# A change to a kernel

A Trainium2 kernel in raw Bass. Each change is traced through the code before it is run; then its result is given, and at the end why.

## The inputs

The reference program's inputs, by name, type and shape:

~~~text
x: float32 [8, 512, 512]
ctx_1024: float32 [8, 120, 512]
g_xattn: float32 [1]
g_ffn: float32 [1]
L0_xattn_Wq: float32 [512, 512]
L0_xattn_bq: float32 [512]
L0_xattn_Wk: float32 [512, 512]
L0_xattn_bk: float32 [512]
L0_xattn_Wv: float32 [512, 512]
L0_xattn_bv: float32 [512]
L0_xattn_We: float32 [8, 512, 512]
L0_xattn_be: float32 [8, 512]
L0_xattn_Wo: float32 [512, 512]
L0_xattn_bo: float32 [512]
L0_ffn_w_gate: float32 [512, 8]
L0_ffn_w_expert: float32 [512, 512]
L0_ffn_b_expert: float32 [512]
~~~

## The kernel

This version passes the check below. Parts that the changes do not touch are left out, as marked.

~~~python
from contextlib import ExitStack
import concourse.bass as bass
from concourse import mybir
F32 = mybir.dt.float32
F32R = mybir.dt.float32r
F16 = mybir.dt.float16
BF16 = mybir.dt.bfloat16
U32 = mybir.dt.uint32
ALU = mybir.AluOpType
ACT = mybir.ActivationFunctionType
AX = mybir.AxisListType
P = 128
B, S, D = 8, 512, 512
SK = 120
H, DK = 16, 32
NE = 8
CAP = 100
NT = S // P
NK = D // P
HJ = P // DK
HALF = B // 2
QK_SCALE = 16.0
V_SCALE = 16.0
ATTN_SCALE = 4.0
RDEN_SCALE = 64.0
# ... lines 26 to 31 stand in the diff
STACK = 3 * DK + 1
NW = 4
ACT_STACKS = ((2, 0), (2, 1))
STACK_DMAS = 3 * HJ - len(ACT_STACKS)
FAR = 1.0e6
def build(nc, x, ctx, g_xattn, g_ffn, Wq, bq, Wk, bk, Wv, bv, We, be, Wo, bo, w_gate, w_expert, b_expert, out):
# ... lines 38 to 42 left out
    with ExitStack() as st:
        def sb(name, shape, dt):
            return st.enter_context(nc.sbuf_tensor(name, shape, dt))
        def sem(name):
            return st.enter_context(nc.semaphore(name))
        xb = sb("xb", [P, NX, NT, D], F32)
# ... lines 49 to 56 left out
        mix_bias = sb("mix_bias", [P, D], F32)
        ident = sb("ident", [P, P], F32)
# ... lines 59 to 67 left out
        wog = sb("wog", [P, NK, 2 * NE], F32)
        cb_col = sb("cb_col", [P, 1], F32)
        route_hi = sb("route_hi", [P, 2, NK, DK], F16)
        route_lo = sb("route_lo", [P, 2, NK, DK], F16)
        part_x = sb("part_x", [P, 2, S], F32)
        partT = sb("partT", [P, S], F32)
        pos_half = sb("pos_half", [P, NT], F32)
        std1 = sb("std1", [P, 3, NT], F32)
        bias_rows = sb("bias_rows", [3 * NK, P], F32)
        bias_cols = sb("bias_cols", [P, 3 * NK], F32)
        bias_unit = sb("bias_unit", [P, 3 * NK], F32)
# ... lines 79 to 84 stand in the diff
        token_iota = sb("token_iota", [P, NT], F32)
        rank8 = sb("rank8", [P, NT, NE], F32)
        table = sb("table", [CAP, NW, NE], F32)
        b_bc = sb("b_bc", [P, D], F32)
# ... lines 89 to 92 left out
        rstd = sb("rstd", [P, 4, NT], F32)
        x0_shift = sb("x0_shift", [P, NT], F32)
        with ExitStack() as pro:
            def pb(name, shape, dt):
# ... lines 97 to 106 stand in the diff
        attn_hi = sb("attn_hi", [P, NK, S], F16)
        attn_lo = sb("attn_lo", [P, NK, S], F16)
        rden = sb("rden", [P, S], F32)
        rden_hi = sb("rden_hi", [P, S], F16)
        rden_both = sb("rden_both", [P, S], F16)
        xn_hi = sb("xn_hi", [P, NK, NT, P], F16)
        xn_lo = sb("xn_lo", [P, NK, NT, P], F16)
# ... lines 114 to 119 left out
        xn = sb("xn", [P, NT, D], F32)
        xnT_hi = sb("xnT_hi", [P, NK, S], F16)
        xnT_lo = sb("xnT_lo", [P, NK, S], F16)
# ... lines 123 to 151 left out
        ps = st.enter_context(nc.psum_tensor("ps", [P, 8, 512], F32))
        quad = ps[:, 0:4, :]
        num_b, den_b, g0_b, g1_b = (ps[:, i, :] for i in range(4, 8))
        pair_b = (g1_b, g0_b)
        s_const = sem("s_const")
        s_bqk = sem("s_bqk")
        s_gates = sem("s_gates")
        s_set = sem("s_set")
        s_setv = sem("s_setv")
        s_tanh = sem("s_tanh")
        s_wt = {n: [sem(f"s_{n}{i}") for i in range(NK)] for n in ("wkT", "wvT", "wqT", "woT")}
        s_raw = [sem(f"s_raw{i}") for i in range(5)]
        s_ctx = [sem(f"s_ctx{i}") for i in range(B)]
        s_pt = sem("s_pt")
        s_pa = sem("s_pa")
        s_pv = sem("s_pv")
        s_ws = sem("s_ws")
# ... lines 169 to 171 left out
        s_mv1 = sem("s_mv1")
        s_ve1 = sem("s_ve1")
# ... lines 174 to 179 stand in the diff
        s_xlo = sem("s_xlo")
        s_q = sem("s_q")
# ... lines 182 to 215 left out
        s_mgh = sem("s_mgh")
        s_mgl = sem("s_mgl")
# ... lines 218 to 256 left out
        SET, SETV, N_CONST = 13, 23, 3 + NK
        units, made, late = [], {}, []
        def unit(name, pe, needs=(), act=None, dve=None):
            n_act = sum(u["act"] is not None for u in units) + (act is not None)
            n_dve = sum(u["dve"] is not None for u in units) + (dve is not None)
# ... lines 262 to 268 stand in the diff
            units.append(dict(pe=pe, needs=list(needs), free=before, bank=ps[:, bank, :], bank_no=bank,
                              act=act, dve=dve, done=done))
            made[name] = done
        def needs_of(*names):
            return [w for n in names for w in made[n]]
        def copy_evac(i, dst, view):
# ... lines 275 to 277 left out
        def pair_evac(hi, lo, view, scale):
            return dict(act=lambda e, b: e.activation(hi, view(b), ACT.Copy, scale=scale),
                        dve=lambda e, b: e.scalar_tensor_tensor(out=lo, in0=view(b), scalar=scale,
                                                                in1=hi, op0=ALU.mult, op1=ALU.subtract))
        def turn(src_of, n, cols, rows):
            def pe(e, b):
                for i in range(n):
                    ins = e.transpose(b[0:rows, i * cols:(i + 1) * cols], src_of(i), ident[0:cols, 0:cols])
                return ins
            return pe
        consts = [(s_set, 2)]
# ... lines 289 to 301 left out
        def weight_units(name, whole=None, pair=None, scale=1.0):
            for i in range(NK):
                pe = turn(lambda k, i=i: slots[slot_of[name]][:, i, k * P:(k + 1) * P], NK, P, P)
                cols = slice(i * P, (i + 1) * P)
                view = lambda b: b.rearrange("p (k s) -> p k s", k=NK)
                if pair is None:
                    evac = copy_evac(i, whole[:, :, cols], view)
                else:
                    evac = pair_evac(pair[0][:, :, cols], pair[1][:, :, cols], view, scale)
                unit((name, i), pe, consts + [(s_wt[name][i], 16)], **evac)
        def products3(e, out_, a, b):
            steps = [(k, pa, pb_) for k in range(NK) for pa, pb_ in ((0, 0), (0, 1), (1, 0))]
# ... lines 314 to 319 left out
                def pe(e, b, g=g):
                    return products3(e, b[:, 0:HALF * SK],
                                     lambda p, k: (wkT_hi, wkT_lo)[p][:, k, g * P:(g + 1) * P],
                                     lambda p, k: (ctxT_hi, ctxT_lo)[p][:, k, lo_b * SK:hi_b * SK])
# ... lines 324 to 332 left out
        def v_unit(b_):
            def pe(e, b):
                return products3(e, b[0:SK, :], lambda p, k: (ctxT_hi, ctxT_lo)[p][:, k, b_ * SK:(b_ + 1) * SK],
                                 lambda p, k: (mixT_hi, mixT_lo)[p][:, k, :])
            unit(("v", b_), pe,
                 needs_of(*[("wvT", k) for k in range(NK)], ("ctxT", b_)) + [(s_const, 16 * N_CONST)],
                 dve=lambda e, b: e.scalar_tensor_tensor(out=v_all[:, b_, :], in0=b[0:SK, :], scalar=1.0 / V_SCALE,
                                                          in1=bv_bc[:, :], op0=ALU.mult, op1=ALU.add))
        def be_unit():
            def col(e, b):
                for k in range(NK):
# ... lines 344 to 351 stand in the diff
                    ins = e.matmul(b[:, 0:NE], ones_col[:, 0:1].to_broadcast([P, P]), wg[:, k, :],
                                   start=(k == 0), stop=(k == NK - 1))
                return ins
            unit("wg_mean", mean, [(s_const, 16 * N_CONST), (s_set, 4)],
# ... lines 356 to 359 left out
            def pe(e, b):
                for o in range(NK):
                    for n in range(NK):
                        ins = e.matmul(b[:, o * NE:(o + 1) * NE], slots[slot_of["woT"]][:, n, o * P:(o + 1) * P],
                                       wgc[:, n, NE:2 * NE], start=(n == 0), stop=(n == NK - 1))
                return ins
# ... lines 366 to 368 left out
        def gate_bias_unit():
            def pe(e, b):
                for o in range(NK):
                    e.matmul(b[0:2 * NE, 0:1], wog[:, o, :], be_col[:, o:o + 1], start=(o == 0), stop=False)
                for n in range(NK):
                    ins = e.matmul(b[0:2 * NE, 0:1], wgc[:, n, :], bias_cols[:, 2 * NK + n:2 * NK + n + 1],
                                   start=False, stop=(n == NK - 1))
                return ins
# ... lines 377 to 401 stand in the diff
        k_units(0)
        for b_ in range(HALF, B):
            ctx_unit(b_)
# ... lines 405 to 411 stand in the diff
        gate_out_unit()
        v_unit(1)
# ... lines 414 to 424 stand in the diff
        last_turn = {n: 1 + max(i for i, u in enumerate(units) if u["done"] == made[(n, NK - 1)])
                     for n in ("wkT", "wvT", "wqT", "woT")}
        last_turn["woT"] = 1 + max(i for i, u in enumerate(units) if u["done"] == made["wog"])
        CTX_TURNED = 1 + max(i for i, u in enumerate(units) if u["done"] == made[("ctxT", B - 1)])
        last_k = {h: made[("k", h, NK - 1)] for h in range(2)}
# ... lines 430 to 436 left out
        def ok(b):
            return 0 <= b < B
# ... lines 439 to 460 left out
                e.wait_ge(s_x2l, i + 1)
        def places_bank(b):
# ... lines 463 to 469 stand in the diff
        @block.sync
        def _(e):
            def load(dst, src, s):
                e.dma_start(dst, src).then_inc(s, 16)
# ... lines 474 to 494 left out
            load_tiles("woT", Wo)
            load(xb[:, 0, :, :], x_rows[0], s_x[0])
            for ex in range(NE):
# ... lines 498 to 500 left out
                if before:
                    n = before[-1]
                    if n in last_turn:
                        e.wait_ge(s_pt, last_turn[n])
                    else:
                        e.wait_ge(s_ws, max(1, int(n[2:])))
                load(slots[slot], w_view(We[ex]), s_raw[slot])
                if ex == 2:
                    load(xb[:, 1, :, :], x_rows[1], s_x[1])
            e.wait_ge(s_pt, last_turn["woT"])
            load(xb[:, 2, :, :], x_rows[2], s_x[2])
# ... lines 512 to 521 stand in the diff
                    slot = (r + 1) % 2
                    e.wait_ge(s_sc, 4 * max(0, r))
                    load(k_stack[0:3 * DK, slot, :, :], k_scratch[r + 1], s_ks[slot])
# ... lines 525 to 527 left out
                if 0 <= r <= B - 3:
# ... lines 529 to 531 left out
                    else:
                        e.wait_ge(s_ws, NE - 1)
# ... lines 534 to 557 left out
        def _(e):
            def mm(out_, a, b, start=True, stop=True, **kw):
                return e.matmul(out_, a, b, start=start, stop=stop, **kw)
            def prepare(_, i):
                u = units[i]
                for s_, n in u["needs"] + u["free"]:
                    e.wait_ge(s_, n)
                u["pe"](e, u["bank"]).then_inc(s_pt, 1)
# ... lines 566 to 568 left out
            def parts3(bank, a_hi, a_lo, b_hi, b_lo, hi_wait=None, lo_wait=None, steps_of=slice(None)):
                steps = [(a_hi(k), b(k), hi_wait, k) for k in range(NK) for b in (b_hi, b_lo)]
                steps += [(a_lo(k), b_hi(k), lo_wait, k) for k in range(NK)]
                for i, (a, b, wait, k) in list(enumerate(steps))[steps_of]:
                    if wait:
                        e.wait_ge(wait[0], wait[1] + k + 1)
                    ins = mm(bank, a, b, start=(i == 0), stop=(i == len(steps) - 1))
# ... lines 576 to 582 stand in the diff
                    e.wait_ge(s_rsh, 16 * (b + 1))
                    e.wait_ge(s_ks[b % 2], 16 * (b // 2 + 1))
                    e.wait_ge(s_mx, 4 * b + 4)
# ... lines 586 to 591 left out
            def weight_sums(b, g):
# ... lines 593 to 598 left out
                for j in range(HJ):
                    row = slice(j * DK, (j + 1) * DK)
# ... lines 601 to 603 left out
            def value_sums(b, g):
                if g:
                    e.wait_ge(s_num, 4 * b + g)
                for j in range(HJ):
                    row = slice(j * DK, (j + 1) * DK)
                    col = g * P + j * DK
                    ins = mm(num_b[row, :], v_all[:, b, col:col + DK], probs[:, g % 2, j, :])
                ins.then_inc(s_val, 1)
            def values(b, g):
                weight_sums(b, g)
# ... lines 614 to 627 stand in the diff
                tail_bank_free(e, "x2", t)
                for k in range(NK):
                    ins = e.transpose(tail_bank("x2", t)[:, k * P:(k + 1) * P], xn[:, t, k * P:(k + 1) * P],
                                      ident[:, :])
                ins.then_inc(s_x2t, 1)
            def route3(bank, part, hi, lo):
                for i, (w, a) in enumerate(((route_hi, hi), (route_lo, hi), (route_hi, lo))):
                    for k in range(NK):
# ... lines 636 to 643 stand in the diff
                    e.wait_ge(s_route, 2)
                elif b == 1:
                    e.wait_ge(s_qhi, 4)
                    e.wait_ge(s_qlo, 4)
                route3(g0_b, 0, xnT_hi, xnT_lo).then_inc(s_px, 1)
# ... lines 649 to 658 left out
            def q_steps(b, g, steps_of):
                col = slice(g * P, (g + 1) * P)
                return parts3(pair_b[g % 2], lambda k: wqT_hi[:, k, col], lambda k: wqT_lo[:, k, col],
                              lambda k: xnT_hi[:, k, :], lambda k: xnT_lo[:, k, :], steps_of=steps_of)
            def q_begin(b, g):
# ... lines 664 to 671 stand in the diff
                        e.wait_ge(s_tab, b - 2)
                elif g == 1:
                    e.wait_ge(s_pxe, b + 1)
                    if b == 1:
                        e.wait_ge(s_mgh, 1)
                        e.wait_ge(s_mgl, 1)
# ... lines 678 to 683 left out
            def q_end(b, g):
                q_steps(b, g, slice(6, 3 * NK)).then_inc(s_q, 1)
# ... lines 686 to 688 left out
            def max_scores(b, g):
# ... lines 690 to 694 left out
                for t in range(NT):
                    for j in range(HJ):
                        row = slice(j * DK, (j + 1) * DK)
                        ins = mm(quad[:, j, t * SK:(t + 1) * SK], q_hi[row, g, t * P:(t + 1) * P], k_hi[row, b, g, :])
                ins.then_inc(s_ms, 1)
            def spread_rden(b, g):
                bank = (den_b, num_b)[g % 2]
# ... lines 702 to 707 left out
                mm(bank, head_sel[:, g, :], rden_both[:, :]).then_inc(s_bc, 1)
# ... lines 709 to 728 left out
            def mix_low(b, t):
                mix_steps(b, t, slice(2 * NK, 3 * NK)).then_inc(s_mix, 1)
# ... lines 731 to 737 left out
            def places(b, _):
# ... lines 739 to 747 left out
                bank = places_bank(b)[:, 0:NT * NE]
# ... lines 749 to 751 left out
            def table_rows(b, _):
# ... lines 753 to 760 left out
                for t in range(NT):
                    ins = mm(table_bank(b)[0:CAP, 0:NW * NE], place_hot[:, t, :],
                             entry[:, t, :, :].rearrange("p w e -> p (w e)"), start=(t == 0), stop=(t == NT - 1))
                ins.then_inc(s_tb, 1)
            def late_unit(i):
                return prepare, 1, N_FIRST + i
# ... lines 767 to 773 stand in the diff
                (values, 0, 1), (route_x, 1, 0), (scores, 0, 3), (gate_mix, 0, 0), (q_tile, 1, 0),
                (values, 0, 2), (places, -1, 0), (max_scores, 1, 0), (values, 0, 3),
# ... lines 776 to 789 left out
            def expert3(bank, hi, lo):
                steps = [(hi(k), b(k)) for k in range(NK) for b in (lambda k: wqT_hi[:, k, :], lambda k: wqT_lo[:, k, :])]
# ... lines 792 to 795 left out
            def row_product(_, x_):
# ... lines 797 to 805 left out
                expert3(quad[:, x_ % 4, :], lambda k: xnT_hi[:, k, tok], lambda k: xnT_lo[:, k, tok]).then_inc(s_tmm, 1)
# ... lines 807 to 826 left out
        def _(e):
            def act(out_, in_, func=ACT.Copy, **kw):
                return e.activation(out_, in_, func, **kw)
            def store_k(half):
                for s_, n in last_k[half]:
                    e.wait_ge(s_, n)
                for part, src in enumerate((k_hi, k_hi, k_lo)):
                    for j in range(HJ):
                        bs = slice(half * HALF, (half + 1) * HALF)
                        e.dma_start(k_scratch[bs, part * DK:(part + 1) * DK, j, :].rearrange("b d s -> d b s"),
                                    src[j * DK:(j + 1) * DK, bs, :, :].rearrange("d b g s -> d b (g s)")
                                    ).then_inc(s_kst, 16)
            def prepare(_, i):
                u = units[i]
# ... lines 841 to 871 stand in the diff
                act(rden_hi[:, :], rden[:, :], scale=hi_sign[:, 0:1]).then_inc(s_rhi, 1)
            def shift_row(b, _):
                e.wait_ge(s_mt, b + 1)
                e.wait_ge(s_rsh, 16 * b)
                act(shift[:, :], den_b[0:H, :], scale=1.0 / SHIFT_UNIT).then_inc(s_sh, 1)
# ... lines 877 to 881 left out
            def exp(b, g):
                if b == 0 and g == 0:
                    e.wait_ge(s_ws, NE - 1)
                e.wait_ge(s_sc, 4 * b + g + 1)
                e.wait_ge(s_val, max(0, 4 * b + g - 1))
                act(probs[:, g % 2, :, :], quad[0:SK, :, :], ACT.Exp,
                    scale=1.0 / (QK_SCALE * QK_SCALE * float(DK) ** 0.5)).then_inc(s_ex, 1)
            def q_high(b, g):
# ... lines 890 to 892 left out
                act(q_hi[:, g, :], pair_b[g % 2], ACT.Identity, bias=bias_cols[:, g:g + 1]).then_inc(s_qhi, 1)
            def stack_q(b, i):
# ... lines 895 to 899 left out
            def value_out(b, g):
# ... lines 901 to 903 left out
                act(attn[:, g, :], num_b, scale=1.0 / RDEN_SCALE).then_inc(s_num, 1)
            def route_x_out(b, _):
                e.wait_ge(s_px, b + 1)
                e.wait_ge(s_pte, max(0, b - 1))
                act(part_x[:, b % 2, :], g0_b).then_inc(s_pxe, 1)
# ... lines 909 to 911 left out
            def expert_high(b, _):
                if b == B - 1:
                    e.wait_ge(s_we, 16)
                    e.wait_ge(s_q, 4 * B)
                    act(wqT_hi[:, :, :], xb[:, B % NX, :, :], scale=FFN_SCALE).then_inc(s_wehi, 1)
# ... lines 917 to 924 stand in the diff
                if x_ >= 4:
                    e.wait_ge(s_tt, x_ - 3)
                act(row_n[:, x_ % 4, :], rows[:, x_, :], ACT.Identity, scale=table[:, 3, x_:x_ + 1],
                    bias=row_shift[:, x_:x_ + 1]).then_inc(s_txn, 1)
            def row_high(_, x_):
# ... lines 930 to 935 left out
                act(xnT_hi[:, :, (x_ % 4) * P:(x_ % 4) * P + CAP],
                    tail_bank("row", x_).rearrange("p (k s) -> p k s", k=NK)[:, :, 0:CAP]).then_inc(s_thi, 1)
            def x2_high(b, t):
                e.wait_ge(s_x2t, t + 1)
                e.wait_ge(s_rq, 16 * STACK_DMAS * B)
                e.wait_ge(s_ms, 4 * B)
                act(q_hi[:, :, t * P:(t + 1) * P],
# ... lines 943 to 951 stand in the diff
                (route_x_out, 1, 0), (exp, 0, 3), (gate_mix_high, 0, 0), (q_high, 1, 0), (x_hi, 2, 2), (x_hi, 2, 3),
                (value_out, 0, 2), (value_out, 0, 3), (gate_exp, -1, 0),
                (q_high, 1, 1), (rden_high, 0, 0), (q_high, 1, 2), (attn_high, 0, 0), (attn_high, 0, 1),
                (attn_high, 0, 2), (attn_high, 0, 3), (q_high, 1, 3),
                (stack_q, 1, 0), (stack_q, 1, 1), (expert_high, 1, 0), (shift_row, 1, 0), (exp, 1, 0),
# ... lines 957 to 968 left out
        def _(e):
            e.memset(wgc[:, :, :], 0.0).then_inc(s_setv, 1)
            e.memset(den_sel[:, :, :], 0.0).then_inc(s_setv, 1)
            e.wait_ge(s_setv, 2)
            for g in range(NK):
                e.memset(den_sel[:, g, g::NK], 1.0 / (ATTN_SCALE * RDEN_SCALE)).then_inc(s_setv, 1)
            e.wait_ge(s_set, 2)
            for g in range(NK):
                e.tensor_tensor(head_sel[:, g, :].rearrange("p (j d) -> p j d", d=DK),
                                ident[:, g::DK].unsqueeze(2).to_broadcast([P, HJ, DK]),
                                ident[:, NK + g::DK].unsqueeze(2).to_broadcast([P, HJ, DK]),
                                ALU.add).then_inc(s_setv, 1)
            e.tensor_reduce(low_row[:, :], ident[:, :].rearrange("p (m o g) -> p o m g", o=2, g=NK)[:, 1, :, :],
                            AX.XY, ALU.add).then_inc(s_setv, 1)
            e.wait_ge(s_setv, 11)
            e.tensor_scalar(hi_sign[:, :], low_row[:, :], 2.0, -1.0, ALU.mult, ALU.add).then_inc(s_setv, 1)
            e.tensor_reduce(gate_sum[:, :], ident[:, :].rearrange("p (k c) -> p c k", k=NK)[:, 0:2 * NE, :],
                            AX.X, ALU.add).then_inc(s_setv, 1)
            e.wait_ge(s_setv, 13)
            for half, unit_of in enumerate((1.0 / GATE_SCALE, 1.0 / (ATTN_SCALE * MIX_SCALE))):
                cols = slice(half * NE, (half + 1) * NE)
                e.tensor_scalar(gate_sum[:, cols], gate_sum[:, cols], unit_of, None, ALU.mult).then_inc(s_setv, 1)
            for part in (route_hi, route_lo):
                e.memset(part[:, :, :, :], 0.0).then_inc(s_setv, 1)
            e.memset(cb_col[:, :], 0.0).then_inc(s_setv, 1)
            e.memset(wog[:, :, :], 0.0).then_inc(s_setv, 1)
            e.memset(bias_unit[:, 0:2 * NK], QK_SCALE).then_inc(s_setv, 1)
            e.memset(bias_unit[:, 2 * NK:3 * NK], 1.0).then_inc(s_setv, 1)
            e.wait_ge(s_setv, SETV - 2)
            def stats1(b, t):
# ... lines 999 to 1001 left out
                e.bn_stats(bn_raw[:, 0, t, :], xb[:, b % NX, t, :]).then_inc(s_bn1, 1)
# ... lines 1003 to 1006 left out
            def prepare(_, i):
                u = units[i]
                if u["dve"] is not None:
                    e.wait_ge(s_pt, i + 1)
                    if u["act"] is not None:
                        e.wait_ge(*u["done"][0])
                    u["dve"](e, u["bank"]).then_inc(s_pv, 1)
# ... lines 1014 to 1026 stand in the diff
                prepare(0, i)
                if units[i]["done"] == made["wg_mean"]:
                    e.wait_ge(*made["wg_mean"][0])
                    e.tensor_scalar(route_hi[:, 0, :, 0:NE], wgc[:, :, NE:2 * NE], GATE_SCALE, None,
                                    ALU.mult).then_inc(s_route, 1)
                    e.wait_ge(s_route, 1)
                    e.scalar_tensor_tensor(out=route_lo[:, 0, :, 0:NE], in0=wgc[:, :, NE:2 * NE], scalar=GATE_SCALE,
                                           in1=route_hi[:, 0, :, 0:NE], op0=ALU.mult,
                                           op1=ALU.subtract).then_inc(s_route, 1)
                if units[i]["done"] == made[("woT", NK - 1)]:
# ... lines 1037 to 1052 stand in the diff
                e.tensor_scalar(cb_col[0:2 * NE, :], cb_col[0:2 * NE, :], tanh_g[0:2 * NE, 0:1], ATTN_SCALE * MIX_SCALE,
                                ALU.mult, ALU.mult).then_inc(s_setv, 1)
            def reciprocal(b, _):
# ... lines 1056 to 1059 left out
            def rden_low(b, _):
                e.wait_ge(s_rhi, b + 1)
                e.wait_ge(s_rec, b + 1)
                e.scalar_tensor_tensor(out=rden_both[:, :], in0=rden[:, :], scalar=low_row[:, 0:1],
                                       in1=rden_hi[:, :], op0=ALU.mult, op1=ALU.subtract).then_inc(s_rlo, 1)
            def divide(b, g):
                e.wait_ge(s_bc, 4 * b + g + 1)
                e.tensor_tensor(attn[:, g, :], (den_b, num_b)[g % 2], attn[:, g, :], ALU.mult).then_inc(s_at, 1)
            def x1_tile(b, t):
                e.wait_ge(s_mix, 4 * b + t + 1)
                e.wait_ge(s_xbias, b + 1)
                row = xb[:, b % NX, t, :]
                e.scalar_tensor_tensor(out=row, in0=pair_b[t % 2], scalar=1.0 / (ATTN_SCALE * MIX_SCALE), in1=row,
                                       op0=ALU.mult, op1=ALU.add).then_inc(s_x1, 1)
            def stats2(b, t):
                e.wait_ge(s_x1, 4 * b + t + 1)
                e.wait_ge(s_mv2, 4 * b)
                e.bn_stats(bn_raw[:, 1, t, :], xb[:, b % NX, t, :]).then_inc(s_bn2, 1)
# ... lines 1078 to 1083 left out
            def moment2(b, t):
                e.wait_ge(s_bn2, 4 * b + t + 1)
                e.bn_aggr(mv[:, 2 + b % 2, t, :], bn_raw[:, 1, t, :]).then_inc(s_mv2, 1)
# ... lines 1087 to 1093 stand in the diff
                e.wait_ge(s_qhi, 4 * b + g + 1)
                e.scalar_tensor_tensor(out=q_lo[:, g, :], in0=pair_b[g % 2], scalar=bias_cols[:, g:g + 1],
                                       in1=q_hi[:, g, :], op0=ALU.add, op1=ALU.subtract).then_inc(s_qlo, 1)
            def maxima(b, g):
# ... lines 1098 to 1101 left out
            steps = [0]
            def link(ins):
                steps[0] += 1
                ins.then_inc(s_g, 1)
                e.wait_ge(s_g, steps[0])
            def wide(a):
                return a.unsqueeze(2).to_broadcast([P, NT, NE])
            def route_sum(b, _):
                e.wait_ge(s_setv, SETV)
# ... lines 1111 to 1113 left out
                e.scalar_tensor_tensor(out=partT[:, :], in0=num_b, scalar=cb_col[:, 0:1], in1=part_x[:, b % 2, :],
                                       op0=ALU.add, op1=ALU.add).then_inc(s_pte, 1)
            def logit_sum(b, _):
# ... lines 1117 to 1120 left out
                e.tensor_tensor(l_raw[:, :, :], l_raw[:, :, :], lg[:, :, 1, :], ALU.add).then_inc(s_lraw, 1)
            def logit_gap(b, _):
# ... lines 1123 to 1126 left out
                e.tensor_tensor(l_sub[:, :, :], l_dif[:, :, :], wide(rstd[:, 2 + b % 2, :]), ALU.mult).then_inc(s_lsub, 1)
# ... lines 1128 to 1142 left out
            def gate_value(b, _):
                e.wait_ge(s_lexp, b + 1)
                e.wait_ge(s_en, b)
                link(e.tensor_reduce(l_sum[:, :], l_exp[:, :, :], AX.X, ALU.add))
                e.reciprocal(gate[:, :], l_sum[:, :]).then_inc(s_gt, 1)
# ... lines 1148 to 1157 stand in the diff
                    e.scalar_tensor_tensor(out=wqT_lo[:, :, :], in0=xb[:, B % NX, :, :], scalar=FFN_SCALE,
                                           in1=wqT_hi[:, :, :], op0=ALU.mult, op1=ALU.subtract).then_inc(s_welo, 1)
            def read_places(b, _):
# ... lines 1161 to 1163 left out
                e.tensor_tensor(place_all[:, :, :], pl, choice[:, :, :], ALU.mult).then_inc(s_plr, 1)
                e.wait_ge(s_plr, b + 1)
                link(e.tensor_reduce(place[:, :], place_all[:, :, :], AX.X, ALU.add))
            def enter(b, _):
# ... lines 1168 to 1175 left out
                e.tensor_tensor(entry[:, :, 1, :], choice[:, :, :], wide(gate[:, :]), ALU.mult).then_inc(s_en, 1)
            def add_table(b, _):
                e.wait_ge(s_tb, b + 1)
                e.wait_ge(s_tab, b)
                flat = "p w e -> p (w e)"
                tab = table[:, :, :].rearrange(flat)
# ... lines 1182 to 1188 stand in the diff
                (scale_bias, 1, 0), late_unit(4),
            ])
            run(range(0, B - 1), [
# ... lines 1192 to 1203 left out
            def row_index(_, __):
                e.wait_ge(s_tab, B - 1)
                link(e.tensor_scalar(far[:, :], table[:, 0, :], 0.0, FAR, ALU.is_equal, ALU.mult))
                e.scalar_tensor_tensor(out=row_ix[:, :], in0=far[:, :], scalar=-1.0, in1=table[:, 0, :],
                                       op0=ALU.add, op1=ALU.add).then_inc(s_row, 1)
                e.scalar_tensor_tensor(out=row_shift[:, :], in0=table[:, 2, :], scalar=-1.0, in1=table[:, 3, :],
                                       op0=ALU.mult, op1=ALU.mult).then_inc(s_row, 1)
                e.tensor_scalar(coef[:, :], table[:, 1, :], tanh_g[0:CAP, 1:2], 1.0 / FFN_SCALE,
                                ALU.mult, ALU.mult).then_inc(s_row, 1)
                e.tensor_scalar(bias_coef[:, :], table[:, 1, :], tanh_g[0:CAP, 1:2], None, ALU.mult).then_inc(s_row, 1)
            def row_lo(_, x_):
# ... lines 1215 to 1218 left out
                bank = tail_bank("row", x_).rearrange("p (k s) -> p k s", k=NK)[:, :, 0:CAP]
                e.tensor_tensor(xnT_lo[:, :, tok], bank, xnT_hi[:, :, tok],
                                ALU.subtract).then_inc(s_tlo, 1)
            def row_bias(_, x_):
# ... lines 1223 to 1225 left out
                e.scalar_tensor_tensor(out=rows[:, x_, :], in0=b_bc[0:CAP, :], scalar=bias_coef[:, x_:x_ + 1],
                                       in1=rows[:, x_, :], op0=ALU.mult, op1=ALU.add).then_inc(s_rb, 1)
            def row_out(_, x_):
                e.wait_ge(s_tmm, x_ + 1)
                e.wait_ge(s_rb, x_ + 1)
                e.scalar_tensor_tensor(out=rows[:, x_, :], in0=quad[0:CAP, x_ % 4, :], scalar=coef[:, x_:x_ + 1],
                                       in1=rows[:, x_, :], op0=ALU.mult, op1=ALU.add).then_inc(s_to, 1)
            def last_attn_low(b, g):
# ... lines 1234 to 1236 left out
                e.tensor_tensor(attn_lo[:, g, :], attn[:, g, :], attn_hi[:, g, :],
                                ALU.subtract).then_inc(s_alo, 1)
            def x2_lo(_, t):
                e.wait_ge(s_x2h, t + 1)
                tok = slice(t * P, (t + 1) * P)
                e.tensor_tensor(q_lo[:, :, tok], tail_bank("x2", t).rearrange("p (k s) -> p k s", k=NK),
                                q_hi[:, :, tok], ALU.subtract).then_inc(s_x2l, 1)
            def last_coefs(b, _):
                e.wait_ge(s_gt, b + 1)
                e.scalar_tensor_tensor(out=last_coef[:, :], in0=place[:, :], scalar=CAP + 0.5, in1=gate[:, :],
                                       op0=ALU.is_lt, op1=ALU.mult).then_inc(s_lc, 1)
                e.wait_ge(s_lc, 1)
                e.tensor_scalar(last_gate[:, :], last_coef[:, :], tanh_g[:, 1:2], None, ALU.mult).then_inc(s_lc, 1)
                e.wait_ge(s_lc, 2)
                e.tensor_scalar(last_coef[:, :], last_gate[:, :], 1.0 / FFN_SCALE, None, ALU.mult).then_inc(s_lc, 1)
            def last_bias(b, t):
# ... lines 1253 to 1255 left out
                row = xb[:, b % NX, t, :]
                e.scalar_tensor_tensor(out=row, in0=b_bc[:, :], scalar=last_gate[:, t:t + 1], in1=row,
                                       op0=ALU.mult, op1=ALU.add).then_inc(s_lb, 1)
            def last_out(b, t):
# ... lines 1260 to 1262 left out
                row = xb[:, b % NX, t, :]
                e.scalar_tensor_tensor(out=row, in0=quad[:, t, :], scalar=last_coef[:, t:t + 1], in1=row,
                                       op0=ALU.mult, op1=ALU.add).then_inc(s_lo, 1)
# ... lines 1266 to 1286 left out
        def _(e):
# ... lines 1288 to 1365 left out
            def add_bias(b, _):
                e.wait_ge(s_setv, SETV)
                e.wait_ge(s_xn, 4 * b + 4)
                for t in range(NT):
                    row = xb[:, b % NX, t, :]
# ... lines 1371 to 1421 left out
~~~

## The check

Each version is built for the chip and then run in the instruction-level simulator with its race detector on. The run must end, and the outputs must be finite and agree with the reference within bounds. A version can fail by a data race, a semaphore race, a deadlock, NaN or inf, wrong values, a read of memory that it has not written, or a refusal by the build. The simulator fills memory that was never written with NaN and refuses most reads of bytes that still belong to an earlier tile.

## Change 1, to the kernel above

~~~diff
--- before.py
+++ after.py
@@ -26,6 +26,9 @@
 MIX_SCALE = 64.0
 FFN_SCALE = 64.0
 GATE_SCALE = 64.0
+SUM_SCALE = 16.0
+OUT_SCALE = 64.0
+BIAS_SCALE = 16.0
 SHIFT_UNIT = 1024.0
 EPS = 1e-5
 NX = 4
@@ -79,6 +82,7 @@
         gates = sb("gates", [P, 2], F32)
         tanh_g = sb("tanh_g", [P, 2], F32)
         mix_scale = sb("mix_scale", [P, 1], F32)
+        gate_scale = sb("gate_scale", [P, 1], F32)
         neg_half = sb("neg_half", [P, NT], F32)
         ones_col = sb("ones_col", [P, 1], F32)
         place_iota = sb("place_iota", [P, CAP], F32)
@@ -97,10 +101,15 @@
                 return pro.enter_context(nc.sbuf_tensor(name, shape, dt))
             raw = [pb(f"raw{i}", [P, NK, D], F32) for i in range(3)]
             w_sum = pb("w_sum", [P, NK, D], F32)
-            woT = pb("woT", [P, NK, D], F32)
+            woT_hi = pb("woT_hi", [P, NK, D], F16)
+            woT_lo = pb("woT_lo", [P, NK, D], F16)
             be_sb = pb("be_sb", [NE, D], F32)
             bo_bc = pb("bo_bc", [P, D], F32)
             be_col = pb("be_col", [P, NK], F32)
+            be_hi = pb("be_hi", [P, NK], F16)
+            be_lo = pb("be_lo", [P, NK], F16)
+            sum_hi = pb("sum_hi", [P, NK, D], F16)
+            sum_lo = pb("sum_lo", [P, NK, D], F16)
         probs = sb("probs", [SK, 2, HJ, S], F32)
         attn = sb("attn", [P, NK, S], F32)
         rows = sb("rows", [CAP, NE, D], F32)
@@ -174,6 +183,8 @@
         s_rs1 = sem("s_rs1")
         s_xn = sem("s_xn")
         s_x0s = sem("s_x0s")
+        s_sumh = sem("s_sumh")
+        s_suml = sem("s_suml")
         s_xth = sem("s_xth")
         s_xtl = sem("s_xtl")
         s_xhi = sem("s_xhi")
@@ -262,7 +273,7 @@
             done = ([(s_pa, n_act)] if act else []) + ([(s_pv, n_dve)] if dve else [])
             i = len(units)
             if late:
-                bank = (4, 7, 6, 4, 7)[i - late[0]]
+                bank = (4, 7, 6, 4, 7, 6)[i - late[0]]
                 before = next(u["done"] for u in reversed(units) if u["bank_no"] == bank)
             else:
                 bank, before = i % 8, units[i - 8]["done"] if i >= 8 else []
@@ -344,8 +355,12 @@
                     ins = e.matmul(b[:, k:k + 1], be_sb[:, k * P:(k + 1) * P], ones_col[0:NE, :],
                                    start=True, stop=True)
                 return ins
+            def parts(e, b):
+                e.tensor_scalar(be_col[:, :], b[:, 0:NK], 1.0 / NE, None, ALU.mult)
+                return e.scalar_tensor_tensor(out=be_lo[:, :], in0=b[:, 0:NK], scalar=BIAS_SCALE / NE, in1=be_hi[:, :],
+                                              op0=ALU.mult, op1=ALU.subtract)
             unit("be_col", col, [(s_const, 16 * N_CONST), (s_set, 4)],
-                 dve=lambda e, b: e.tensor_scalar(be_col[:, :], b[:, 0:NK], 1.0 / NE, None, ALU.mult))
+                 act=lambda e, b: e.activation(be_hi[:, :], b[:, 0:NK], ACT.Copy, scale=BIAS_SCALE / NE), dve=parts)
         def gate_mean_unit():
             def mean(e, b):
                 for k in range(NK):
@@ -377,25 +392,37 @@
             unit("cb", pe, needs_of("wog", "be_col", "bias"),
                  dve=lambda e, b: e.tensor_copy(cb_col[0:2 * NE, :], b[0:2 * NE, 0:1]))
         def mix_units():
-            def row(e, b):
-                for k in range(NK):
-                    ins = e.matmul(b[:, :], be_col[:, k:k + 1].to_broadcast([P, P]), woT[:, k, :],
-                                   start=(k == 0), stop=(k == NK - 1))
+            def three(e, b, left, right):
+                steps = [(o, i, j) for o in range(NK) for i, j in ((0, 0), (0, 1), (1, 0))]
+                for n, (o, i, j) in enumerate(steps):
+                    ins = e.matmul(b[:, :], left(i, o), right[j][:, o, :], start=(n == 0), stop=(n == len(steps) - 1))
                 return ins
-            unit("mix_bias", row, needs_of("be_col", *[("woT", k) for k in range(NK)]) + [(s_const, 16 * N_CONST)],
-                 dve=lambda e, b: e.tensor_tensor(mix_bias[:, :], b[:, :], bo_bc[:, :], ALU.add))
+            wo = (woT_hi, woT_lo)
+            unit("mix_bias", lambda e, b: three(e, b, lambda i, o: (be_hi, be_lo)[i][:, o:o + 1].to_broadcast([P, P]), wo),
+                 needs_of("be_col", *[("woT", k) for k in range(NK)]) + [(s_const, 16 * N_CONST)],
+                 dve=lambda e, b: e.scalar_tensor_tensor(out=mix_bias[:, :], in0=b[:, :],
+                                                         scalar=1.0 / (BIAS_SCALE * OUT_SCALE), in1=bo_bc[:, :],
+                                                         op0=ALU.mult, op1=ALU.add))
             for k in range(NK):
                 def pe(e, b, k=k):
-                    for o in range(NK):
-                        ins = e.matmul(b[:, :], w_sum[:, o, k * P:(k + 1) * P], woT[:, o, :],
-                                       start=(o == 0), stop=(o == NK - 1))
-                    return ins
-                unit(("mix", k), pe, needs_of(*[("woT", o) for o in range(NK)]) + [(s_ws, NE - 1)]
+                    return three(e, b, lambda i, o: (sum_hi, sum_lo)[i][:, o, k * P:(k + 1) * P], wo)
+                unit(("mix", k), pe, needs_of(*[("woT", o) for o in range(NK)]) + [(s_sumh, 1), (s_suml, 1)]
                      + ([(s_qhi, 3 + k), (s_qlo, 3 + k)] if k < 2 else []),
                      act=lambda e, b, k=k: e.activation(mixT_hi[:, k, :], b, ACT.Copy, scale=mix_scale[:, 0:1]),
                      dve=lambda e, b, k=k: e.scalar_tensor_tensor(
                          out=mixT_lo[:, k, :], in0=b, scalar=mix_scale[:, 0:1], in1=mixT_hi[:, k, :],
                          op0=ALU.mult, op1=ALU.subtract))
+        def gate_units():
+            def pe(e, b):
+                for o in range(NK):
+                    ins = e.matmul(b[0:NE, :], wog[:, o, NE:2 * NE], w_sum[:, o, :], start=(o == 0), stop=(o == NK - 1))
+                return ins
+            unit("gateT", pe, needs_of("wog") + [(s_ws, NE - 1)],
+                 act=lambda e, b: e.activation(partT[0:NE, :], b[0:NE, :], ACT.Copy, scale=gate_scale[0:NE, 0:1]))
+        def x_unit(t):
+            cols = slice(t * P, (t + 1) * P)
+            unit(("x", t), turn(lambda k: xn[:, t, k * P:(k + 1) * P], NK, P, P), consts + [(s_xn, t + 1)],
+                 **pair_evac(xnT_hi[:, :, cols], xnT_lo[:, :, cols], lambda b: b.rearrange("p (k s) -> p k s", k=NK), 1.0))
         weight_units("wkT", pair=(wkT_hi, wkT_lo), scale=QK_SCALE)
         for b_ in range(HALF):
             ctx_unit(b_)
@@ -405,7 +432,7 @@
         weight_units("wvT", pair=(mixT_hi, mixT_lo), scale=V_SCALE)
         k_units(1)
         weight_units("wqT", pair=(wqT_hi, wqT_lo), scale=QK_SCALE)
-        weight_units("woT", whole=woT)
+        weight_units("woT", pair=(woT_hi, woT_lo), scale=OUT_SCALE)
         be_unit()
         gate_mean_unit()
         v_unit(0)
@@ -414,11 +441,15 @@
         gate_bias_unit()
         for b_ in range(2, B):
             v_unit(b_)
+            if b_ in (4, 5):
+                x_unit(2 * b_ - 8)
+                x_unit(2 * b_ - 7)
         N_FIRST = len(units)
         FIRST_ACT = sum(u["act"] is not None for u in units)
         FIRST_DVE = sum(u["dve"] is not None for u in units)
         late.append(N_FIRST)
         mix_units()
+        gate_units()
         N_LATE = len(units) - N_FIRST
         N_ACT = sum(u["act"] is not None for u in units)
         N_DVE = sum(u["dve"] is not None for u in units)
@@ -463,7 +494,7 @@
             return den_b if b == B - 1 else g1_b if b == B - 2 else g0_b
         def table_bank(b):
             return g0_b if b == B - 3 else g1_b
-        def turn(e, dst, src, s):
+        def turn_rows(e, dst, src, s):
             e.dma_start(dst.rearrange("p k (t s) -> p (k t) s", t=NT), src.rearrange("p k t s -> p (k t s)"),
                         transpose=True).then_inc(s, 16)
         block = st.enter_context(nc.Block())
@@ -512,10 +543,10 @@
             def turn_x(b):
                 e.wait_ge(s_q, 4 * b)
                 e.wait_ge(s_px, b)
-                e.wait_ge(s_xhi, 4 * (b + 1))
-                turn(e, xnT_hi, xn_hi, s_xth)
-                e.wait_ge(s_xlo, 4 * (b + 1))
-                turn(e, xnT_lo, xn_lo, s_xtl)
+                e.wait_ge(s_xhi, 4 * b)
+                turn_rows(e, xnT_hi, xn_hi, s_xth)
+                e.wait_ge(s_xlo, 4 * b)
+                turn_rows(e, xnT_lo, xn_lo, s_xtl)
             first_units_over(e)
             for r in range(-1, B):
                 if ok(r + 1):
@@ -576,7 +607,7 @@
                 return ins
             def scores(b, g):
                 if g == 0:
-                    e.wait_ge(s_setv, SETV)
+                    e.wait_ge(s_setv, SETV - 2)
                     e.wait_ge(s_set, SET + 2)
                     e.wait_ge(s_rq, 16 * STACK_DMAS * (b + 1))
                     e.wait_ge(s_rsk, len(ACT_STACKS) * (b + 1))
@@ -614,14 +645,12 @@
                 value_sums(b, g)
             def gate_mix(b, _):
                 if b == 0:
-                    e.wait_ge(s_ws, NE - 1)
                     e.wait_ge(s_pxe, 2)
-                    for s_, n in made["wog"]:
+                    for s_, n in made["gateT"]:
                         e.wait_ge(s_, n)
                     for k in range(NK):
-                        for o in range(NK):
-                            ins = mm(g0_b[:, k * NE:(k + 1) * NE], w_sum[:, o, k * P:(k + 1) * P],
-                                     wog[:, o, NE:2 * NE], start=(o == 0), stop=(o == NK - 1))
+                        ins = e.transpose(g0_b[:, k * NE:(k + 1) * NE], partT[0:NE, k * P:(k + 1) * P],
+                                          ident[0:NE, 0:NE])
                     ins.then_inc(s_mg, 1)
             def x2_turn(b, t):
                 e.wait_ge(s_x2n, t + 1)
@@ -636,8 +665,8 @@
                         ins = mm(bank[k * DK:(k + 1) * DK, :], w[:, part, k, :], a[:, k, :], start=(i == 0), stop=(i == 2))
                 return ins
             def route_x(b, _):
-                e.wait_ge(s_xth, 16 * (b + 1))
-                e.wait_ge(s_xtl, 16 * (b + 1))
+                e.wait_ge(s_xth, 16 * b)
+                e.wait_ge(s_xtl, 16 * b)
                 if ok(b - 2):
                     e.wait_ge(s_x1, 4 * (b - 1))
                 if b == 0:
@@ -664,8 +693,8 @@
                 if g == 0:
                     if b == 0:
                         first_units_over(e)
-                    e.wait_ge(s_xth, 16 * (b + 1))
-                    e.wait_ge(s_xtl, 16 * (b + 1))
+                    e.wait_ge(s_xth, 16 * b)
+                    e.wait_ge(s_xtl, 16 * b)
                     if ok(b - 2):
                         e.wait_ge(s_x1, 4 * (b - 1) - 1)
                     if ok(b - 3):
@@ -767,7 +796,7 @@
             run([-1], [
                 (q_tile, 1, 0), (route_x, 1, 0), (max_scores, 1, 0), (q_tile, 1, 1), (q_tile, 1, 2), (max_scores, 1, 1),
                 (q_tile, 1, 3), (max_scores, 1, 2), late_unit(0), (max_scores, 1, 3), late_unit(1), (max_turn, 1, 0),
-                late_unit(2), late_unit(3), (scores, 1, 0), late_unit(4),
+                late_unit(2), late_unit(3), (scores, 1, 0), late_unit(4), late_unit(5),
             ])
             run(range(0, B - 1), [
                 (logits, -1, 0), (table_rows, -2, 0), (scores, 0, 1), (values, 0, 0), (scores, 0, 2),
@@ -841,31 +870,33 @@
                 if u["act"] is not None:
                     e.wait_ge(s_pt, i + 1)
                     u["act"](e, u["bank"]).then_inc(s_pa, 1)
+            def x_hi(b, t):
+                e.wait_ge(s_xn, 4 * b + t + 1)
+                e.wait_ge(s_xth, 16 * (b - 1))
+                act(xn_hi[:, :, t, :], xn[:, t, :].rearrange("p (k s) -> p k s", k=NK)).then_inc(s_xhi, 1)
+            def first_rows():
+                e.wait_ge(s_gates, 16 * 2)
+                act(tanh_g[:, :], gates[:, :], ACT.Tanh).then_inc(s_tanh, 1)
+                e.wait_ge(s_tanh, 1)
+                act(mix_scale[:, :], tanh_g[:, 0:1], scale=MIX_SCALE / (NE * SUM_SCALE * OUT_SCALE)).then_inc(s_tanh, 1)
+                act(gate_scale[:, :], tanh_g[:, 0:1], scale=MIX_SCALE / NE).then_inc(s_tanh, 1)
+                e.wait_ge(s_tanh, 3)
+                e.wait_ge(s_pt, CTX_TURNED)
+                e.wait_ge(s_x0s, 2)
+                for t in range(NT):
+                    act(xn[:, t, :], xb[:, 0, t, :], ACT.Identity, scale=rstd[:, 0, t:t + 1],
+                        bias=x0_shift[:, t:t + 1]).then_inc(s_xn, 1)
             for i in range(N_FIRST):
+                if units[i]["done"] == made[("x", 0)]:
+                    first_rows()
                 prepare(0, i)
                 for half in range(2):
                     if i >= 4 and units[i - 4]["done"] == made[("k", half, NK - 1)]:
                         store_k(half)
-            e.wait_ge(s_gates, 16 * 2)
-            act(tanh_g[:, :], gates[:, :], ACT.Tanh).then_inc(s_tanh, 1)
-            e.wait_ge(s_tanh, 1)
-            act(mix_scale[:, :], tanh_g[:, 0:1], scale=MIX_SCALE / NE).then_inc(s_tanh, 1)
-            e.wait_ge(s_tanh, 2)
-            def x_hi(b, t):
-                e.wait_ge(s_xn, 4 * b + t + 1)
-                e.wait_ge(s_xth, 16 * b)
-                act(xn_hi[:, :, t, :], xn[:, t, :].rearrange("p (k s) -> p k s", k=NK)).then_inc(s_xhi, 1)
-            e.wait_ge(s_pt, CTX_TURNED)
-            e.wait_ge(s_x0s, 2)
-            for t in range(NT):
-                act(xn[:, t, :], xb[:, 0, t, :], ACT.Identity, scale=rstd[:, 0, t:t + 1],
-                    bias=x0_shift[:, t:t + 1]).then_inc(s_xn, 1)
-                x_hi(0, t)
-            e.wait_ge(s_xhi, 4)
-            turn(e, xnT_hi, xn_hi, s_xth)
-            e.wait_ge(s_xlo, 4)
-            turn(e, xnT_lo, xn_lo, s_xtl)
             first_units_over(e)
+            def sum_high(_, __):
+                e.wait_ge(s_ws, NE - 1)
+                act(sum_hi[:, :, :], w_sum[:, :, :], scale=SUM_SCALE).then_inc(s_sumh, 1)
             def rden_high(b, _):
                 e.wait_ge(s_rec, b + 1)
                 e.wait_ge(s_bc, 4 * b)
@@ -917,8 +948,8 @@
             def gate_mix_high(b, _):
                 if b == 0:
                     e.wait_ge(s_mg, 1)
-                    act(route_hi[:, 1, :, NE:2 * NE], g0_b[:, 0:NK * NE].rearrange("p (k e) -> p k e", k=NK),
-                        scale=mix_scale[:, 0:1]).then_inc(s_mgh, 1)
+                    act(route_hi[:, 1, :, NE:2 * NE],
+                        g0_b[:, 0:NK * NE].rearrange("p (k e) -> p k e", k=NK)).then_inc(s_mgh, 1)
             def row_norm(_, x_):
                 e.wait_ge(s_ga[x_], 16)
                 e.wait_ge(s_row, 2)
@@ -943,9 +974,10 @@
                     tail_bank("x2", t).rearrange("p (k s) -> p k s", k=NK)).then_inc(s_x2h, 1)
             late_unit = lambda i: (prepare, 1, N_FIRST + i)
             run([-1], [
-                (q_high, 1, 0), (route_x_out, 1, 0), (q_high, 1, 1), (q_high, 1, 2), (q_high, 1, 3), (stack_q, 1, 0),
+                (q_high, 1, 0), (route_x_out, 1, 0), (sum_high, 1, 0), (q_high, 1, 1), (q_high, 1, 2), (q_high, 1, 3),
+                (stack_q, 1, 0),
                 (stack_q, 1, 1), late_unit(1), (x_hi, 2, 0), (x_hi, 2, 1), (shift_row, 1, 0), late_unit(2),
-                (x_hi, 2, 2), (x_hi, 2, 3), late_unit(3), (exp, 1, 0), late_unit(4),
+                (x_hi, 2, 2), (x_hi, 2, 3), late_unit(3), (exp, 1, 0), late_unit(4), late_unit(5),
             ])
             run(range(0, B - 1), [
                 (exp, 0, 1), (value_out, 0, 0), (exp, 0, 2), (x_hi, 2, 0), (value_out, 0, 1), (x_hi, 2, 1),
@@ -1014,13 +1046,13 @@
             def normalise1(b, t):
                 e.wait_ge(s_rs1, b + 1)
                 e.wait_ge(s_mv1, 4 * b + 4)
-                if ok(b - 1):
-                    e.wait_ge(s_xlo, 4 * (b - 1) + t + 1)
+                if ok(b - 2):
+                    e.wait_ge(s_xlo, 4 * (b - 2) + t + 1)
                 e.tensor_scalar(xn[:, t, :], xb[:, b % NX, t, :], mv[:, b % 2, t, 0:1], rstd[:, b % 2, t:t + 1],
                                 ALU.subtract, ALU.mult).then_inc(s_xn, 1)
             def x_lo(b, t):
-                e.wait_ge(s_xhi, 4 * b + t + 1)
-                e.wait_ge(s_xtl, 16 * b)
+                e.wait_ge(s_xhi, 4 * (b - 1) + t + 1)
+                e.wait_ge(s_xtl, 16 * (b - 1))
                 e.tensor_tensor(xn_lo[:, :, t, :], xn[:, t, :].rearrange("p (k s) -> p k s", k=NK),
                                 xn_hi[:, :, t, :], ALU.subtract).then_inc(s_xlo, 1)
             for i in range(N_FIRST):
@@ -1037,16 +1069,17 @@
                     for t in range(NT):
                         stats1(0, t)
                     moments1(0, 0)
-                if units[i]["done"] in (made[("v", 2)], made[("v", 3)]):
-                    for t in (0, 1) if units[i]["done"] == made[("v", 2)] else (2, 3):
-                        x_lo(0, t)
                 if units[i]["done"] == made[("v", 5)]:
                     for t in range(NT):
                         stats1(1, t)
                     moments1(1, 0)
             first_units_over(e)
+            def sum_low(_, __):
+                e.wait_ge(s_sumh, 1)
+                e.scalar_tensor_tensor(out=sum_lo[:, :, :], in0=w_sum[:, :, :], scalar=SUM_SCALE, in1=sum_hi[:, :, :],
+                                       op0=ALU.mult, op1=ALU.subtract).then_inc(s_suml, 1)
             def scale_bias(_, __):
-                e.wait_ge(s_tanh, 2)
+                e.wait_ge(s_tanh, 1)
                 e.wait_ge(*made["mix_bias"][0])
                 e.wait_ge(*made["cb"][0])
                 e.tensor_scalar(mix_bias[:, :], mix_bias[:, :], tanh_g[:, 0:1], None, ALU.mult).then_inc(s_setv, 1)
@@ -1087,7 +1120,7 @@
             def normalise2(b, t):
                 e.wait_ge(s_rs2, b + 1 + t // 2)
                 e.wait_ge(s_mv2, 4 * b + t + 1)
-                e.wait_ge(s_xlo, 4 * b + t + 1)
+                e.wait_ge(s_xlo, 4 * (b - 1) + t + 1)
                 e.tensor_scalar(xn[:, t, :], xb[:, b % NX, t, :], mv[:, 2 + b % 2, t, 0:1],
                                 rstd[:, 2 + b % 2, t:t + 1], ALU.subtract, ALU.mult).then_inc(s_x2n, 1)
             def q_low(b, g):
@@ -1148,10 +1181,9 @@
             def gate_mix_low(b, _):
                 if b == 0:
                     e.wait_ge(s_mgh, 1)
-                    e.scalar_tensor_tensor(out=route_lo[:, 1, :, NE:2 * NE],
-                                           in0=g0_b[:, 0:NK * NE].rearrange("p (k e) -> p k e", k=NK),
-                                           scalar=mix_scale[:, 0:1], in1=route_hi[:, 1, :, NE:2 * NE],
-                                           op0=ALU.mult, op1=ALU.subtract).then_inc(s_mgl, 1)
+                    e.tensor_tensor(route_lo[:, 1, :, NE:2 * NE],
+                                    g0_b[:, 0:NK * NE].rearrange("p (k e) -> p k e", k=NK),
+                                    route_hi[:, 1, :, NE:2 * NE], ALU.subtract).then_inc(s_mgl, 1)
             def expert_low(b, _):
                 if b == B - 1:
                     e.wait_ge(s_wehi, 1)
@@ -1182,7 +1214,8 @@
                 e.tensor_tensor(tab, table_bank(b)[0:CAP, 0:NW * NE], tab, ALU.add).then_inc(s_tab, 1)
             late_unit = lambda i: (prepare, 1, N_FIRST + i)
             run([-1], [
-                (q_low, 1, 0), (maxima, 1, 0), (q_low, 1, 1), (q_low, 1, 2), (maxima, 1, 1), (q_low, 1, 3),
+                (q_low, 1, 0), (maxima, 1, 0), (q_low, 1, 1), (sum_low, 1, 0), (q_low, 1, 2), (maxima, 1, 1),
+                (q_low, 1, 3),
                 (maxima, 1, 2), late_unit(0), (maxima, 1, 3),
                 (normalise1, 2, 0), (normalise1, 2, 1), (normalise1, 2, 2), (normalise1, 2, 3),
                 late_unit(1), (x_lo, 2, 0), (x_lo, 2, 1), late_unit(2), (x_lo, 2, 2), (x_lo, 2, 3), late_unit(3),
~~~

### Trace

1. Hunks in order.
- Three scale constants, `gate_scale` [P,1].
- Prologue scope: `woT` F32 becomes `woT_hi`/`woT_lo` F16; `be_hi`, `be_lo`, `sum_hi`, `sum_lo` are added.
- Semaphores `s_sumh`, `s_suml`; the late bank list gains a sixth entry, 6.
- `be_col` unit gets an ACT part and two DVE instructions.
- `mix_units` uses three F16 products; `gate_units` (bank 6, `partT[0:NE]`) and `x_unit` (`xnT_hi/lo`) are new.
- `turn` on DMA becomes `turn_rows`; the `s_xhi`, `s_xlo`, `s_xth`, `s_xtl` counts drop by one batch.
- `scores` waits `SETV - 2`; `gate_mix` transposes `partT`.
- ACT: `first_rows`, `sum_high`; DVE: `sum_low`; run lists for r = -1 altered; `gate_mix_high/low` lose the scale.

2. Scales. `mix_scale` = tanh*64/(8*16*64); the product carries 16*64, so the result is tanh*64/8, the old figure. `gate_scale` = tanh*64/8 applied to the unscaled F32 product, also the old figure. `mix_bias` divides by 16*64, and `be_hi` carries 16/NE. The arithmetic agrees.

3. `be_col`: does the DVE read `be_hi` too early? `prepare` on DVE does `e.wait_ge(*u["done"][0])`, which is the ACT count. The increment sits on the second DVE instruction; the Trainium skill's VectorE queue is strict FIFO (PSUM page), and `be_col` is not read by the second one. Nothing remains open there.

4. `s_setv`: 2+4+4+1 = 11, then 12, 13, 15, 17 (route parts), 18, 19, 21. `SETV - 2` is 21, and `scale_bias` makes 22 and 23. The PE in `scores` needs the setup constants only, so 21 covers them. Does the dropped wait unprotect bank 6 for `route_x(1)`? `route_x(1)` waits `s_xtl >= 16`; that turn waits `s_xlo >= 4`, reached only after DVE `x_lo` tiles 2 and 3, which follow DVE `late_unit(2)`. Closed.

5. Bank 6 with `late_unit(5)`: its `before` is late unit 2, the mix unit k=1. The next writer is `route_x(1)`, which follows `values(0,1)`; that consumes `probs` from `exp(0,1)`, queued on ACT after `late_unit(5)`. The waits of `weight_sums` are left out, but the data dependency is theirs. `gate_mix(0)` waits `s_pxe >= 2` and `made["gateT"]`. Its four transposes take [8,128] to [128,8] with `ident[0:8,0:8]`, giving the shape of the old result.

6. x counts. Batch 0 no longer passes through `xn_hi`. `x_hi(1,t)` waits `s_xn >= 5+t` and `s_xth >= 0`; `turn_x(1)` waits `s_xhi >= 4`, produced by batch 1. `x_lo(1,t)` waits `s_xhi >= t+1`. `route_x(1)` waits 16. A middle batch, b=3: `turn_x` waits `s_xhi >= 12`, the sum of batches 1 to 3. The last, b=7: 28, which is seven batches. For b=0, `xnT` comes from the x units, and `first_units_over` precedes `q_begin(0,0)`. `normalise1(1,t)` overwrites `xn` after the first units. Consistent.

7. Prologue memory. Is each new F16 tensor still alive when a tensor that reuses its bytes is first written? All of `pro` is printed, as are the allocations from `probs` to `xn_lo`. Offsets from the base of `pro`, in bytes per partition:
- `raw0..2`: 0 to 24576; `w_sum` to 32768; `woT_hi` to 36864; `woT_lo` to 40960.
- `be_sb` to 43008; `bo_bc` to 45056.
- `be_col` 16, `be_hi` 8, `be_lo` 8: to 45088 without padding.
- `sum_hi` to 49184; `sum_lo` to 53280.
After the scope closes:
- `probs` to 16384; `attn` to 24576; `rows` to 40960; `attn_hi` to 45056; `attn_lo` to 49152.
- `rden` to 51200; `rden_hi` to 52224; `rden_both` to 53248; `xn_hi` to 57344.
So `sum_lo` ends 32 bytes inside `xn_hi`. Padding of the three small tensors can only widen that. The old scope ended at 45072, far from `xn_hi`.

8. Which elements? The last 32 bytes of `sum_lo` are `sum_lo[:, 3, 496:512]`; without padding they coincide with `xn_hi[:, 0, 0, 0:16]`. The reader is `sum_lo[:, o, k*P:(k+1)*P]` with o=3 and k=3, which is `("mix", 3)` = `late_unit(4)`. The writer is `x_hi(1, 0)`, since it stores `xn_hi[:, :, 0, :]`.

9. Order. DVE runs `sum_low` near the head of the r=-1 list and `normalise1(1,0)` later. `x_hi(1,0)` waits `s_xn >= 5`, thus after `sum_low`. On ACT, `(x_hi, 2, 0)` stands before `(shift_row, 1, 0)`. On the PE, `(scores, 1, 0)` waits `s_rsh >= 16`, the transfer of the shift row that `shift_row` produces (the issuing lines are left out), and `late_unit(4)` comes after `scores`. Therefore the PE reads these bytes after ACT has put normalised x there. No wait holds `x_hi` back until mix 3 is done; the chain orders the two the wrong way round, so this is not an unordered pair but a settled corruption.

10. Effect. `sum_lo` should hold F16 residues near a thousandth of 16*`w_sum`; the sixteen columns instead hold finite values of order one. The matmul sums them times `woT_hi` into rows 112 to 127 of bank 7, hence `mixT_hi/lo[112:128, 3, :]`. That matrix multiplies attention for every batch, and x1 feeds the routing. The bytes are written and finite, so neither NaN nor an unwritten read appears.

11. Other overlaps. `sum_hi` lies under `attn_lo` and at least 32 bytes of `rden`; `woT_hi/lo` and `w_sum` lie under `rows`. The writes of `attn_lo` and `rden` depend on batch 0 values, which the PE issues after `late_unit(4)`. `be_sb` and `bo_bc` lie under `attn_hi`, written equally late. `sum_lo` under `rden` to `rden_both` is safe by the same order; only `xn_hi` is written early.

12. Weighing. The overlap of at least 32 bytes follows from printed shapes, and the order from the queues makes the corruption occur on every schedule. A data race report is the alternative, should the detector not accept the chain through `s_rsh`. A pass would require the bounds to tolerate wrong entries in at least 16 of 512 mix rows. The forecast is finite but wrong values.

Verdict before the run: it gives wrong values (chance of passing: 12 in 100).

### Result

The version read memory that it had not written, or went out of bounds.

~~~text
RuntimeError: Attempt to read data for sbuf tensor sum_lo (id: 66) accessed memory that's potentially conflicting with
  - xn_hi (line 48, 
~~~

## Trying a fix

Steps 7 to 9 found this: "sum_lo" and "xn_hi" share 32 bytes or more, and x_hi(1, 0) writes before late_unit(4) reads. The simulator refuses that read. Id 66 belongs to sum_lo, line 48 to xn_hi; the rest is cut. A later-written tensor must cover the tail.

~~~diff
--- before.py
+++ after.py
@@ -74,5 +74,4 @@
         route_lo = sb("route_lo", [P, 2, NK, DK], F16)
         part_x = sb("part_x", [P, 2, S], F32)
-        partT = sb("partT", [P, S], F32)
         pos_half = sb("pos_half", [P, NT], F32)
         std1 = sb("std1", [P, 3, NT], F32)
@@ -119,4 +118,5 @@
         rden_hi = sb("rden_hi", [P, S], F16)
         rden_both = sb("rden_both", [P, S], F16)
+        partT = sb("partT", [P, S], F32)
         xn_hi = sb("xn_hi", [P, NK, NT, P], F16)
         xn_lo = sb("xn_lo", [P, NK, NT, P], F16)
~~~

partT now spans 53248 to 55296 from the scope's base, and xn_hi starts at 55296, beyond sum_lo even with padding. The printed writes of partT, gateT's evacuation and route_sum, follow the last mix product. The peak space stays unchanged, likely also under allocator padding. Left are a hidden early write of partT, and faults the early stop hid; together they weigh moderately. Chance of passing: 80 in 100.

The patched version passed the check.

The run bears out that moving `partT` between `rden_both` and `xn_hi` ends the refusal; no later fault showed, and the patched version was not run on a chip. It cures the fault with no added wait and gives up no part of the change. "A later-written tensor must cover the tail": not a must, since `be_col`, `be_hi` and `be_lo` could instead be allocated with `sb` before the prologue scope. By the offsets of step 7, `sum_lo` would then end at 53248, where `xn_hi` starts (not run).

## Why change 1 failed

The deciding rule is that most reads of bytes that belong to another tensor are refused. The check states it for bytes that still belong to an earlier tile; the message shows it for `sum_lo`, whose last bytes `xn_hi` has taken. Before the change, the prologue scope ended well short of `xn_hi`, so the early writes of `xn_hi` touched no prologue tensor. A chip would be harmed too (not run): the code stores normalised x over residues that the matmul still needs.

The trace in hindsight. Steps 7 to 9 hold, with byte figures that leave out padding. Step 10 went wrong: "The bytes are written and finite, so neither NaN nor an unwritten read appears." It treated the category as covering only never-written bytes. The check also refuses most reads under a name whose bytes another tensor has since taken, and that happens at the read, before any output is compared.

Step 12 repeated the slip by weighing only a race report, wrong values and a pass. It even gave the pass a chance on loose bounds, although the refusal does not depend on any bound.

Step 11 left out that `be_col`, `be_hi` and `be_lo` lie under the start of `attn_lo`; the late write order given there covers them as well. The patched version leaves all these other overlaps in place and passes, which agrees with that step.

To carry over. When tensors are added to a scope whose bytes are reused, compare the byte range of each tensor in the scope, since the others may have moved, with that of every tensor allocated after the scope that is written before the old one's last read. An overlapping write followed by a read under the old name is, for most reads, refused at the read, however finite the bytes are.
